# Shifted-window attention block with layer norms and GELU MLP

A Trainium2 kernel in raw Bass, and a series of changes to it. Each change is traced through the code, then its result is given.

The kernel handles 32 images in 8 groups of four, with 16 slots per group and four more in the last; each slot takes one quad through scores, softmax, transpose and the product with the values, at staggered lags. GpSimd centres, subtracts the maximum and forms the inverse deviations, ACT takes squares, exponentials and PSUM copies, DVE takes sums, normalisation and residual adds, PE fills two shared `work` banks by a static task list, and the sync engine moves data by DMA. The first layer norm of the next group runs inside the slots of the current one, in the places that `LN_SLOTS` gives. A closing loop of 32 pieces, the first of them begun in the last group, runs the second layer norm and the MLP, reusing the PSUM banks of the attention phase. Order between engines comes from counting semaphores whose thresholds are mostly computed from group, slot and piece.

## The inputs

The reference program's inputs, by name, type and shape:

~~~text
x: float32 [32, 32, 32, 64]
L0_conv_ln1_g: float32 [64]
L0_conv_ln1_b: float32 [64]
L0_conv_qkv_w: float32 [64, 192]
L0_conv_qkv_b: float32 [192]
L0_conv_proj_w: float32 [64, 64]
L0_conv_proj_b: float32 [64]
L0_conv_rpb: float32 [225, 4]
L0_conv_ln2_g: float32 [64]
L0_conv_ln2_b: float32 [64]
L0_conv_fc1_w: float32 [64, 256]
L0_conv_fc1_b: float32 [256]
L0_conv_fc2_w: float32 [256, 64]
L0_conv_fc2_b: float32 [64]
~~~

## The kernel

This version passes the check below. Parts that the changes do not touch are left out, as marked.

~~~python
from contextlib import ExitStack
import numpy as np
import concourse.bass as bass
from concourse import mybir
F32, F32R, I32 = mybir.dt.float32, mybir.dt.float32r, mybir.dt.int32
ACT = mybir.ActivationFunctionType
ALU = mybir.AluOpType
AXX = mybir.AxisListType.X
P = 128
BATCH, SIDE, C = 32, 32, 64
WIN, SHIFT, HEADS = 8, 4, 4
HD = C // HEADS
N = WIN * WIN
FF = 4 * C
GI = P // SIDE
GROUPS = BATCH // GI
ROW = SIDE * C
PIECE = WIN * C
PIECES = ROW // PIECE
QUADS = (SIDE // WIN) * GI
BANK = 512
IMG = 4 * P
EPS = 1e-5
NEG = -1e9
UPPER = -(1 << 12)
def rel_pos_index():
    at = np.stack(np.meshgrid(np.arange(WIN), np.arange(WIN), indexing="ij")).reshape(2, -1)
    rel = (at[:, :, None] - at[:, None, :]).transpose(1, 2, 0) + (WIN - 1)
    return rel[..., 0] * (2 * WIN - 1) + rel[..., 1]
# ... lines 30 to 43 left out
TR_LAG, PV_LAG, TAIL = 2, 3, 4
LN_SLOTS = {"sum": (0, 0, 1, 1), "centre": (1, 2, 3, 4), "square": (3, 4, 5, 6),
            "square_sum": (4, 5, 6, 7), "rstd": (5, 6, 7, 8), "scale": (8, 9, 10, 11)}
def ln_pieces(stage, s):
    return [i for i, at in enumerate(LN_SLOTS[stage]) if at == s]
def group_slots(last):
    return range(QUADS + TAIL if last else QUADS)
def at_lag(g, s, lag, first, last):
    q = s - lag
    if (q < 0 and first) or q >= QUADS:
        return None
    return q % QUADS, QUADS * g + q + 1
def count_of(g, s, lag):
    return (QUADS // 2) * g + (s - lag) // 2 + 1
def bank_tasks(first, last):
    k = QUADS // GI
    tasks = [(0, "K", 1), (1, "Q", 1), (3, "V", 1), (k, "K", 2), (k + 1, "Q", 2), (k + 3, "V", 2),
             (2 * k, "K", 3), (2 * k, "Q", 3), (2 * k + 3, "V", 3)]
    if not first:
        tasks += [(PV_LAG + j, "Y", j) for j in range(4)]
    if not last:
        tasks += [(2 * k + 3, "XT", 0), (3 * k, "XT", 1), (3 * k, "XT", 2), (3 * k + 1, "XT", 3),
                  (3 * k + 1, "K", GI), (3 * k + 2, "Q", GI), (3 * k + 3, "V", GI)]
    else:
        tasks += [(QUADS + 3, "Y", 4 + j) for j in range(4)]
    return sorted(tasks, key=lambda task: task[0])
FIRST_TASKS = [("XT", 0), ("XT", 1), ("XT", 2), ("XT", 3), ("K", 0), ("Q", 0), ("V", 0)]
GROUP_TASKS = len(bank_tasks(False, False))
BEFORE_GROUP_1 = len(FIRST_TASKS) + len(bank_tasks(True, False))
ALL_TASKS = BEFORE_GROUP_1 + (GROUPS - 2) * GROUP_TASKS + len(bank_tasks(False, True))
assert GROUP_TASKS % 2 == 0
def place(task, groups=0):
    return task % 2, GROUP_TASKS // 2 * groups + task // 2
def tasks_of(g, first, last):
    start, groups = (len(FIRST_TASKS), 0) if first else (BEFORE_GROUP_1, g - 1)
    return [(s, kind, i, *place(start + t, groups))
            for t, (s, kind, i) in enumerate(bank_tasks(first, last))]
def places(g, first, last):
    if first:
        found = {task: place(t) for t, task in enumerate(FIRST_TASKS)}
    else:
        found = {(kind, i % GI): place(BEFORE_GROUP_1 - GROUP_TASKS + t, g - 1)
                 for t, (_, kind, i) in enumerate(bank_tasks(False, False)) if i == GI}
    return found | {(kind, i): (b, n) for _, kind, i, b, n in tasks_of(g, first, last)}
def over_groups(engine, group):
    group(0, 0, True, False)
    with engine.Fori(0, GROUPS // 2 - 1) as k:
        for par in (1, 0):
            group(2 * k + 2 - par, par, False, False)
    group(GROUPS - 1, 1, False, True)
PARAM_COLUMNS = [("wqkv", 3 * P), ("gain", 2), ("shift", 2), ("bqkv", 3), ("bf1", 2), ("bproj", C),
                 ("bf2", 1), ("rpb", HEADS * N), ("mask", 2 * P), ("wproj", P), ("w1", 2 * P),
                 ("w2", 2 * C), ("proj", C)]
def build(nc, x_d, params_d, out_d):
    with ExitStack() as ctx:
        def sb(name, *shape, dtype=F32):
            return ctx.enter_context(nc.sbuf_tensor(name, [P, *shape], dtype))
        def sem(name):
            return ctx.enter_context(nc.semaphore(name))
        bank = [ctx.enter_context(nc.psum_tensor(f"bank{i}", [P, BANK], F32)) for i in range(8)]
# ... lines 104 to 118 left out
        stat_sum = sb("stat_sum", SIDE)
        stat_mean = sb("stat_mean", SIDE)
        stat_sq = sb("stat_sq", SIDE)
        stat_var = sb("stat_var", SIDE)
        stat_rstd = sb("stat_rstd", SIDE)
        keys_mask = sb("keys_mask", 2 * HEADS)
        minus_half = sb("minus_half", SIDE)
        one_over_c = sb("one_over_c", SIDE)
        eps = sb("eps", SIDE)
        inverse = [sb(f"inverse{i}", 2 * HEADS) for i in range(4)]
        ident = sb("ident", P)
        v_bias = sb("v_bias", P)
        y_bias = sb("y_bias", C)
        bias = [sb(f"bias{i}", BANK) for i in range(2)]
        params = sb("params", sum(width for _, width in PARAM_COLUMNS))
        def param(name):
            at = 0
            for other, width in PARAM_COLUMNS:
                if other == name:
                    return params[:, at:at + width]
                at += width
# ... lines 140 to 158 left out
        work = bank[6:8]
        xT2_bank, fc1_bank, fc2_bank, y2_bank = bank[0:2], bank[2:6], bank[6], bank[7]
        x_loaded, params_in = sem("x_loaded"), sem("params_in")
        pool_ready, zeroed = sem("pool_ready"), sem("zeroed")
        params_ready, bias_made = sem("params_ready"), sem("bias_made")
        y_bias_summed, y_bias_made = sem("y_bias_summed"), sem("y_bias_made")
        w1_ready, biases_summed, keys_mask_made = (sem(k) for k in ("w1_ready", "biases_summed",
                                                                  "keys_mask_made"))
        scores_ready = [sem(f"scores_ready{i}") for i in range(2)]
        scores_taken = [sem(f"scores_taken{i}") for i in range(2)]
        negmax_ready = sem("negmax_ready")
        shifted = sem("shifted")
        probs_ready = sem("probs_ready")
        sum_ready, inverse_ready = sem("sum_ready"), sem("inverse_ready")
# ... lines 173 to 190 left out
        xn_v = xn[:, :].rearrange("q (p c w f) -> q p c w f", p=2, c=WIN, w=2)
        def first_half(G, i):
            before = (i - 1) % PIECES
            return (xn_v[:, before // 2, SHIFT:WIN, before % 2, :],
                    x[:, bass.ds(G * ROW + i * PIECE, SHIFT * C)], i * WIN, SHIFT)
        def second_half(G, i):
            return (xn_v[:, i // 2, 0:SHIFT, i % 2, :],
                    x[:, bass.ds(G * ROW + i * PIECE + SHIFT * C, SHIFT * C)], i * WIN + SHIFT, SHIFT)
        COPIES = SIDE // WIN * 2
        KX_DMAS = 2 * HEADS
        KEYS_BY_ACT = 3
        S = GROUPS * PIECES
        block = ctx.enter_context(nc.Block())
        def rows_of(group_dma, g):
            for a in range(GI):
                for r0, r1, s0 in ((0, SIDE - SHIFT, SHIFT), (SIDE - SHIFT, SIDE, 0)):
                    hbm = group_dma[bass.ds(g * GI + a, 1), s0:s0 + r1 - r0]
                    yield (x[SIDE * a + r0:SIDE * a + r1, bass.ds(g * ROW, ROW)],
                           hbm.rearrange("o r c f -> (o r) (c f)"))
        @block.sync
        def _(sp):
            def load(g):
                for dst, src in rows_of(x_d, g):
                    sp.dma_start(dst, src).then_inc(x_loaded, 16)
            def spread_keys(par):
                for j in range(2 * HEADS):
                    rows = slice(HD * j, HD * (j + 1))
                    sp.dma_start(kX[par][rows, j, :], kT[par][rows, :]).then_inc(kX_loaded[par], 16)
            sp.dma_start(params[:, :], params_d).then_inc(params_in, 16)
            load(0)
            sp.wait_ge(x_loaded, 16 * COPIES)
            load(1)
            sp.wait_ge(zeroed, 2)
            def group(g, first, last, load_ahead):
                for s, kind, i, b, before in tasks_of(g, first, last):
                    if kind == "K":
                        sp.wait_ge(work_taken[b], before + 1)
                        spread_keys(i % 2)
                        if i == 1 and load_ahead:
                            sp.wait_ge(x_loaded, 16 * COPIES * (g + 2))
                            load(g + 2)
            group(0, True, False, True)
            with sp.Fori(1, GROUPS - 2) as g:
                group(g, False, False, True)
            group(GROUPS - 2, False, False, False)
            group(GROUPS - 1, False, True, False)
            with sp.Fori(0, GROUPS) as g:
                sp.wait_ge(out_ready, PIECES * g + PIECES)
                for src, dst in rows_of(out_d, g):
                    sp.dma_start(dst, src).then_inc(stored, 16)
            sp.wait_ge(stored, 16 * COPIES * GROUPS)
        @block.gpsimd
        def _(pool):
# ... lines 244 to 252 left out
            def mean(n, u, cols):
                pool.wait_ge(ln_sum, u)
                nc.gpsimd.tensor_tensor(stat_mean[:, cols], stat_sum[:, cols], one_over_c[:, cols],
                                        ALU.mult).then_inc(ln_mean, 1)
                pool.wait_ge(ln_mean, n + 1)
            def rstd(n, u, cols):
                pool.wait_ge(ln_sq, u)
                nc.gpsimd.tensor_tensor(stat_var[:, cols], stat_sq[:, cols], eps[:, cols], ALU.add)\
                  .then_inc(ln_var, 1)
                pool.wait_ge(ln_var, n + 1)
                nc.gpsimd.tensor_tensor(stat_rstd[:, cols], stat_var[:, cols], minus_half[:, cols],
                                        ALU.pow).then_inc(ln_rstd, 1)
                pool.wait_ge(ln_rstd, n + 1)
            def centre(dst, src, c0, n):
                m = stat_mean[:, c0:c0 + n].unsqueeze(2).to_broadcast([P, n, C])
                return nc.gpsimd.tensor_tensor(dst, src.rearrange("q (a f) -> q a f", f=C), m, ALU.add)
            def scale(j):
                chunk = xn[:, j * PIECE:(j + 1) * PIECE].rearrange("q (a f) -> q a f", f=C)
                r = stat_rstd[:, j * WIN:(j + 1) * WIN].unsqueeze(2).to_broadcast([P, WIN, C])
                nc.gpsimd.tensor_tensor(chunk, chunk, r, ALU.mult).then_inc(xn_ready, 1)
            def centre_piece(G, i):
                centre(*first_half(G, i))
                centre(*second_half(G, i)).then_inc(ln_centred, 1)
            def centre2(s, r):
                cols = slice(r * WIN, (r + 1) * WIN)
                mean(GROUPS + s, S + s + 1, cols)
                if not isinstance(s, int) or s >= 4:
                    pool.wait_ge(parts_ready, s - 3)
                centre(xn[:, r * PIECE:(r + 1) * PIECE].rearrange("q (a f) -> q a f", f=C),
                       x[:, bass.ds(s * PIECE, PIECE)], r * WIN, WIN).then_inc(ln_centred, 1)
            def chunk_cols(j):
                return slice(j * WIN, (j + 1) * WIN)
            every = slice(0, SIDE)
            mean(0, PIECES, every)
            centre_piece(0, 0)
            centre(*first_half(0, 1)).then_inc(ln_centred, 1)
            for j in range(PIECES):
                rstd(j, j + 1, chunk_cols(j))
            def add_y_bias(g, i):
                piece = x[:, bass.ds(g * ROW + i * PIECE, PIECE)].rearrange("q (a f) -> q a f", f=C)
                nc.gpsimd.tensor_tensor(piece, piece, y_bias[:, :].unsqueeze(1)
                                        .to_broadcast([P, WIN, C]), ALU.add)
            def group(g, par, first, last):
                for s in range(QUADS):
                    if s >= QUADS - PIECES:
                        if first and s == QUADS - PIECES:
                            pool.wait_ge(y_bias_made, 1)
                        add_y_bias(g, s - (QUADS - PIECES))
                    pool.wait_ge(negmax_ready, QUADS * g + s + 1)
                    top = negmax[s % 4][:, :].unsqueeze(2).to_broadcast([P, 8, N])
                    e = probs[s % 4][:, :].rearrange("q (a m) -> q a m", m=N)
                    nc.gpsimd.tensor_tensor(e, e, top, ALU.add).then_inc(shifted, 1)
                    u = PIECES * (g + 1)
                    for i in ln_pieces("centre", s):
                        if last:
                            centre2(i, i)
                            continue
                        if i == 0:
                            mean(g + 1, u + PIECES, every)
                        centre_piece(g + 1, i)
                    for j in ln_pieces("rstd", s):
                        rstd(u + j, u + j + 1, chunk_cols(j))
                    for j in ln_pieces("scale", s):
                        scale(j)
            over_groups(pool, group)
            def scale2(s, r):
                rstd(S + s, S + s + 1, chunk_cols(r))
                scale(r)
            for s in range(4):
                if s >= 2:
                    scale2(s + 2, (s + 2) % 4)
                centre2(s + 4, s)
            with pool.Fori(1, S // 4 - 1) as k:
                for d in range(4):
                    scale2(4 * k + d + 2, (d + 2) % 4)
                    centre2(4 * k + d + 4, d)
            for s in range(S - 4, S - 2):
                scale2(s + 2, (s + 2) % 4)
        @block.vector
        def _(dve):
            def row_sum(src, cols, n, u):
                if not isinstance(n, int) or n:
                    dve.wait_ge(ln_mean, n)
                nc.vector.tensor_reduce(stat_sum[:, cols], src.rearrange("q (a f) -> q a f", f=C), AXX,
                                        ALU.add, negate=True).then_inc(ln_sum, 1)
            def square_sum(j, r, u):
                dve.wait_ge(ln_squares, u + 1)
                nc.vector.tensor_reduce(stat_sq[:, r * WIN:(r + 1) * WIN],
                                        squares[j % 2][:, :].rearrange("q (a f) -> q a f", f=C),
                                        AXX, ALU.add).then_inc(ln_sq, 1)
            nc.vector.memset(vX[0][:, :, :], 0.0)
            nc.vector.memset(vX[1][:, :, :], 0.0).then_inc(zeroed, 1)
            for b in range(2):
                dve.sem_inc(scores_taken[b], 1)
# ... lines 347 to 351 left out
            for half, i in ((second_half, 1), (first_half, 2), (second_half, 2), (first_half, 3),
# ... lines 353 to 357 left out
                if half == second_half and i > 1:
                    done.then_inc(ln_centred, 1)
            dve.wait_ge(params_in, 16)
            for t in range(3):
                last = nc.vector.tensor_scalar(wqkv[:, t, :], wraw[:, t, :], gain[:, 0:1], None,
                                               ALU.mult)
            last.then_inc(params_ready, 1)
            for j in range(PIECES):
                square_sum(j, j, j)
            dve.wait_ge(pool_ready, 2)
            nc.vector.tensor_reduce(keys_mask[:, :], ident[:, :].rearrange("q (j d) -> q j d", d=HD),
                                    AXX, ALU.add).then_inc(keys_mask_made, 1)
            dve.wait_ge(y_bias_summed, 1)
            nc.vector.tensor_tensor(y_bias[:, :], outs[1][:, 0:C], bproj[:, :], ALU.add)\
              .then_inc(y_bias_made, 1)
            for j in range(PIECES):
                dve.wait_ge(ln_rstd, j + 1)
                chunk = xn[:, j * PIECE:(j + 1) * PIECE].rearrange("q (a f) -> q a f", f=C)
                r = stat_rstd[:, j * WIN:(j + 1) * WIN].unsqueeze(2).to_broadcast([P, WIN, C])
                nc.vector.tensor_tensor(chunk, chunk, r, ALU.mult).then_inc(xn_ready, 1)
                if j >= 2:
                    continue
                r = rpb[:, :].rearrange("q (h m) -> q h m", h=HEADS).unsqueeze(2)\
                    .to_broadcast([P, HEADS, 2, N])
                m = mask[:, j * P:(j + 1) * P].rearrange("q (p m) -> q p m", p=2).unsqueeze(1)\
                    .to_broadcast([P, HEADS, 2, N])
                nc.vector.tensor_tensor(bias[j][:, :].rearrange("q (h p m) -> q h p m", h=HEADS, p=2),
                                        r, m, ALU.add).then_inc(bias_made, 1)
            dve.wait_ge(keys_mask_made, 1)
            b, before = places(0, True, False)["K", 0]
            dve.wait_ge(work_taken[b], before + 1)
            for j in range(KEYS_BY_ACT, 2 * HEADS):
                nc.vector.tensor_scalar(kX[0][:, j, :], kT[0][:, :], keys_mask[:, j:j + 1], None,
                                        ALU.mult).then_inc(kX_loaded[0], 16)
            nc.vector.tensor_scalar(w1[:, :], w1raw[:, :], gain[:, 1:2], None, ALU.mult)\
              .then_inc(w1_ready, 1)
            dve.wait_ge(w1_ready, 1)
            nc.vector.tensor_scalar(w1_upper[:, :].bitcast(I32), w1[:, :].bitcast(I32), UPPER, None,
                                    ALU.bitwise_and).then_inc(w1_ready, 1)
            dve.wait_ge(w1_ready, 2)
            nc.vector.tensor_copy(w1_hi[:, :], w1_upper[:, :])
            nc.vector.tensor_tensor(w1_lo[:, :], w1[:, :], w1_upper[:, :], ALU.subtract)\
              .then_inc(w1_ready, 1)
            dve.wait_ge(bias_made, 2)
            def sum2(s, r):
                row_sum(x[:, bass.ds(s * PIECE, PIECE)], slice(r * WIN, (r + 1) * WIN),
                        GROUPS + (s - 3 if not isinstance(s, int) or s > 3 else 0), S + s)
            def split(s, r, par):
                dve.wait_ge(xn_ready, S + s + 1)
                if not isinstance(s, int) or s >= 2:
                    dve.wait_ge(xT2_ready[1], s - 1)
                chunk = xn[:, r * PIECE:(r + 1) * PIECE].rearrange("q (a f) -> q a f", f=C)
                hi, lo = parts[par][:, :, 0, :], parts[par][:, :, 1, :]
                nc.vector.tensor_scalar(hi.bitcast(I32), chunk.bitcast(I32), UPPER, None,
                                        ALU.bitwise_and).then_inc(hi_ready, 1)
                dve.wait_ge(hi_ready, s + 1)
                nc.vector.tensor_tensor(lo, chunk, hi, ALU.subtract).then_inc(parts_ready, 1)
            def copy_xT2(s, par):
                dve.wait_ge(xT2_ready[0], s + 1)
                nc.vector.tensor_copy(xT2[par][:, 0, :], xT2_bank[0][:, :]).then_inc(xT2_copied[0], 1)
            def group(g, par, first, last):
                tasks = tasks_of(g, first, last)
                for s in group_slots(last):
# ... lines 421 to 444 left out
                    if at := at_lag(g, s, PV_LAG, first, last):
# ... lines 446 to 453 left out
                        nc.vector.tensor_tensor(dst, o, r, ALU.mult)\
                          .then_inc(outs_taken[b], 1)
                    if at := at_lag(g, s, 1, first, last):
                        q, n = at
# ... lines 458 to 463 left out
                            continue
                        if i == 0:
                            dve.wait_ge(x_loaded, 16 * COPIES * (g + 2))
                        row_sum(x[:, bass.ds((g + 1) * ROW + i * PIECE, PIECE)],
                                slice(i * WIN, (i + 1) * WIN), g + 1, PIECES * (g + 1) + i)
                    for j in ln_pieces("square_sum", s):
                        square_sum(j, j, PIECES * (g + 1) + j)
                    for ts, kind, j, b, fill in tasks:
                        if ts != s or kind != "Y":
                            continue
                        dve.wait_ge(work_ready[b], fill + 1)
                        G = g if j >= 4 else g - 1
                        j %= 4
                        w, c0 = j // 2, (j % 2) * SHIFT
                        src = work[b][:, :].rearrange("q (c p f) -> q c p f", c=4, p=2)
                        if (w, c0) != (1, SHIFT):
# ... lines 480 to 482 left out
                            nc.vector.tensor_tensor(dst, src, dst, ALU.add)\
                              .then_inc(work_taken[b], 1)
                            continue
                        for p, col in ((0, 2 * WIN), (1, 0)):
                            dst = x[:, bass.ds(G * ROW + col * C, SHIFT * C)]\
                                .rearrange("q (c f) -> q c f", f=C)
                            done = nc.vector.tensor_tensor(dst, src[:, :, p, :], dst, ALU.add)
                        done.then_inc(work_taken[b], 1)
            over_groups(dve, group)
            for b in range(2):
                dve.wait_ge(work_taken[b], (ALL_TASKS + 1 - b) // 2)
            def step(s, d, sums, copy, squares_sum, halves, add):
                par = d % 2
                if sums:
                    sum2(s + 4, d)
                if copy:
                    copy_xT2(s + 1, 1 - par)
                if squares_sum:
                    square_sum((d + 3) % 4, (d + 3) % 4, S + s + 3)
                if halves:
                    split(s + 2, (d + 2) % 4, par)
                if add:
                    dve.wait_ge(y2_ready, s - 1)
                    dst = x[:, bass.ds((s - 2) * PIECE, PIECE)]
                    nc.vector.tensor_tensor(dst, y2_bank[:, :], dst, ALU.add).then_inc(out_ready, 1)
            for s in range(4):
                step(s, s, True, True, s >= 1, True, s >= 2)
            with dve.Fori(1, S // 4 - 1) as k:
                for d in range(4):
                    step(4 * k + d, d, True, True, True, True, True)
            for s in range(S - 4, S + 2):
                step(s, s % 4, False, s + 1 < S, s + 3 < S, s + 2 < S, True)
        @block.scalar
        def _(act):
            def square(j, r, u, centred_u):
                act.wait_ge(ln_centred, centred_u)
                if not isinstance(u, int) or u >= 2:
                    act.wait_ge(ln_sq, u - 1)
                nc.scalar.activation(squares[j % 2][:, :], xn[:, r * PIECE:(r + 1) * PIECE], ACT.Square,
                                     scale=float(C) ** -0.5).then_inc(ln_squares, 1)
            def take(kind, i, b, fill):
                act.wait_ge(work_ready[b], fill + 1)
                src, par = work[b], i % 2
                if kind == "XT":
                    p, c0 = i // 2, i % 2 * 4
                    dst = xT[:, :].rearrange("q (i p r c) -> q p c i r", p=2, r=WIN, c=WIN)
                    done = nc.scalar.activation(
                        dst[:, p, c0:c0 + 4],
                        src[:, :].rearrange("q (c i r) -> q c i r", c=4, r=WIN), ACT.Copy)
                elif kind == "Q":
                    done = nc.scalar.activation(qT[par][:, :], src[:, :], ACT.Identity,
                                                bias=bqkv[:, 0:1], scale=float(HD) ** -0.5)
                elif kind == "K":
                    done = nc.scalar.activation(kT[par][:, :], src[:, :], ACT.Identity,
                                                bias=bqkv[:, 1:2])
                elif kind == "V":
                    for p in range(2):
                        half = slice(N * p, N * (p + 1))
                        done = nc.scalar.activation(
                            vX[par][half, :, HD * p:HD * (p + 1)],
                            src[half, :].rearrange("q (a d) -> q a d", d=HD), ACT.Copy)
                done.then_inc(work_taken[b], 1)
            act.wait_ge(biases_summed, 1)
            scale = float(HD) ** -0.5
            nc.scalar.activation(bqkv[:, 1:2], bank[0][:, 1:2], ACT.Copy).then_inc(params_ready, 1)
            nc.scalar.activation(v_bias[:, :], bank[0][:, 2:3].to_broadcast([P, P]), ACT.Copy)\
              .then_inc(params_ready, 1)
            nc.scalar.activation(bqkv[:, 0:1], bank[0][:, 0:1], ACT.Copy, scale=scale)\
              .then_inc(params_ready, 1)
            nc.scalar.activation(bf1[:, :], bank[0][:, 3:5], ACT.Copy).then_inc(params_ready, 1)
            for j in range(PIECES):
                square(j, j, j, PIECES)
            for t, (kind, i) in enumerate(FIRST_TASKS):
                b, before = place(t)
                take(kind, i, b, before)
                if kind == "K":
                    act.wait_ge(keys_mask_made, 1)
                    act.wait_ge(work_taken[b], before + 1)
                    for j in range(KEYS_BY_ACT):
                        nc.scalar.activation(kX[0][:, j, :], kT[0][:, :], ACT.Copy,
                                             scale=keys_mask[:, j:j + 1]).then_inc(kX_loaded[0], 16)
            def square2(s, r):
                square(r, r, S + s, S + s + 1)
            def copy_xT2(s, par):
                act.wait_ge(xT2_ready[1], s + 1)
                nc.scalar.activation(xT2[par][:, 1, :], xT2_bank[1][:, :], ACT.Copy)\
                  .then_inc(xT2_copied[1], 1)
            def group(g, par, first, last):
                tasks = tasks_of(g, first, last)
                for s in group_slots(last):
                    if last and s == QUADS + 2:
                        copy_xT2(0, 0)
                    for ts, kind, i, b, fill in tasks:
                        if ts == s and kind != "Y":
                            take(kind, i, b, fill)
                    if at := at_lag(g, s, 1, first, last):
                        q, n = at
                        act.wait_ge(shifted, n)
                        nc.scalar.activation(probs[q % 4][:, :], probs[q % 4][:, :], ACT.Exp)\
                          .then_inc(probs_ready, 1)
                    if at := at_lag(g, s, TR_LAG, first, last):
                        q, n = at
                        b = q % 2
                        act.wait_ge(trans_ready[b], count_of(g, s, TR_LAG))
                        nc.scalar.activation(probsT[b][:, :], trans[b][:, :], ACT.Copy)\
                          .then_inc(trans_copied[b], 1)
                        act.wait_ge(inverse_ready, n)
                        nc.scalar.activation(recip[q % 4][:, :].rearrange("q (a d) -> q a d", d=HD),
                                             inverse[q % 4][:, :].unsqueeze(2)
                                             .to_broadcast([P, 2 * HEADS, HD]), ACT.Copy)\
                          .then_inc(recip_ready, 1)
                    if at := at_lag(g, s, PV_LAG, first, last):
                        b = at[0] % 2
                        act.wait_ge(outs_ready[b], count_of(g, s, PV_LAG))
                        nc.scalar.activation(rT[b][:, :], outs[b][:, P:2 * P], ACT.Copy)\
                          .then_inc(rT_copied[b], 1)
                    for j in ln_pieces("square", s):
                        if last:
                            square2(j, j)
                            continue
                        square(j, j, PIECES * (g + 1) + j,
                               PIECES * (g + 1) + (PIECES if j == 3 else j + 2))
            over_groups(act, group)
            def step(s, d, hid, copy, ahead, out):
                par = d % 2
                if hid:
                    for j in range(4):
                        act.wait_ge(fc1_ready, 4 * s + j + 1)
                        nc.scalar.activation(hidden[par][:, j, :], fc1_bank[j][:, :],
                                             ACT.Gelu_apprx_tanh, bias=bf1[:, j % 2:j % 2 + 1])\
                          .then_inc(gelu_done, 1)
                if copy:
                    copy_xT2(s + 1, 1 - par)
                if ahead:
                    square2(s + 3, (d + 3) % 4)
                if out:
                    act.wait_ge(fc2_ready, s)
                    nc.scalar.activation(y2T[1 - par][:, :], fc2_bank[:, :], ACT.Identity,
                                         bias=bf2[:, 0:1]).then_inc(y2T_copied, 1)
            for s in range(4):
                step(s, s, True, True, s >= 1, s >= 1)
            with act.Fori(1, S // 4 - 1) as k:
                for d in range(4):
                    step(4 * k + d, d, True, True, True, True)
            for s in range(S - 4, S + 1):
                step(s, s % 4, s < S, s + 1 < S, s + 3 < S, True)
        @block.tensor
        def _(pe):
            def mm(out, lhsT, rhs, start=True, stop=True):
                return nc.tensor.matmul(out, lhsT, rhs, start=start, stop=stop)
            def fill(kind, i, b, before, group_par=0):
                if not isinstance(before, int) or before:
                    pe.wait_ge(work_taken[b], before)
                out = work[b]
                if kind == "XT":
                    for k in range(4):
                        jj = 4 * i + k
                        done = nc.tensor.transpose(out[:, k * P:(k + 1) * P],
                                                   xn[:, jj * P:(jj + 1) * P], ident[:, :])
                elif kind in ("Q", "K"):
                    done = mm(out[:, :], wqkv[:, "QKV".index(kind), :],
                              xT[:, i % GI * IMG:(i % GI + 1) * IMG])
                elif kind == "V":
                    for k in range(4):
                        at = i % GI * IMG + k * P
                        done = mm(out[:, k * P:(k + 1) * P], xT[:, at:at + P], wqkv[:, 2, :])
                elif kind == "Y":
                    for k in range(4):
                        jj = 4 * (i % 4) + k
                        done = mm(out[:, k * P:(k + 1) * P], oT[group_par][:, jj * P:(jj + 1) * P],
                                  wproj[:, :])
                done.then_inc(work_ready[b], 1)
            pe.wait_ge(params_in, 16)
            pe.wait_ge(pool_ready, 2)
            for t in range(3):
                mm(bank[0][:, t:t + 1], wraw[:, t, :], shift[:, 0:1], stop=False)
                mm(bank[0][:, t:t + 1], ident[:, :], bqkv_raw[:, t:t + 1], start=False)
            for t in range(2):
                mm(bank[0][:, 3 + t:4 + t], w1raw[0:C, t * P:(t + 1) * P], shift[0:C, 1:2], stop=False)
                done = mm(bank[0][:, 3 + t:4 + t], ident[:, :], bf1_raw[:, t:t + 1], start=False)
            done.then_inc(biases_summed, 1)
            def warm(n):
                for _ in range(n):
                    mm(trans[0][:, :], ident[:, :], params[:, 0:BANK])
            pe.wait_ge(params_ready, 5)
            mm(outs[1][:, 0:C], v_bias[:, :], proj[:, :]).then_inc(y_bias_summed, 1)
            for t, (kind, i) in enumerate(FIRST_TASKS):
                if kind == "K":
                    pe.wait_ge(work_taken[1], t // 2)
                if kind == "XT":
                    warm(2 if i == 0 else 1)
                    pe.wait_ge(xn_ready, i + 1)
                fill(kind, i, *place(t))
            pe.wait_ge(zeroed, 2)
            pe.wait_ge(y_bias_made, 1)
            def transpose_parts(s, par):
                pe.wait_ge(parts_ready, s + 1)
                for w in range(2):
                    if not isinstance(s, int) or s:
                        pe.wait_ge(xT2_copied[w], s)
                    for k in range(4):
                        done = nc.tensor.transpose(
                            xT2_bank[w][:, k * P:(k + 1) * P],
                            xT[:, (8 * par + 2 * k + w) * P:(8 * par + 2 * k + w + 1) * P],
                            ident[:, :])
                    done.then_inc(xT2_ready[w], 1)
            def fc1(s, par):
                for j in range(4):
                    w, half = j // 2, j % 2
                    if half == 0:
                        pe.wait_ge(xT2_copied[w], s + 1)
                    if not isinstance(s, int) or s:
                        pe.wait_ge(gelu_done, 4 * s + j - 3)
                    cols = slice(half * P, (half + 1) * P)
                    mm(fc1_bank[j][:, :], w1_hi[:, cols], xT2[par][:, w, :], stop=False)
                    mm(fc1_bank[j][:, :], w1_lo[:, cols], xT2[par][:, w, :], start=False)\
                        .then_inc(fc1_ready, 1)
            def group(g, par, first, last):
                tasks = tasks_of(g, first, last)
                at_place = places(g, first, last)
                def copied(kind, i):
                    b, before = at_place[kind, i]
                    pe.wait_ge(work_taken[b], before + 1)
                for s in group_slots(last):
                    if last and s == QUADS + 1:
                        for b in range(2):
                            pe.wait_ge(scores_taken[b], (QUADS // 2) * GROUPS + 1)
                        transpose_parts(0, 0)
                    if last and s == QUADS + 3:
                        for b in range(2):
                            pe.wait_ge(trans_copied[b], (QUADS // 2) * GROUPS)
                            pe.wait_ge(outs_taken[b], (QUADS // 2) * GROUPS + 1)
                        pe.wait_ge(w1_ready, 3)
                        fc1(0, 0)
                    if s < QUADS:
                        image, wi = divmod(s, 4)
                        two, b, before = image % 2, s % 2, (QUADS // 2) * g + s // 2
                        if wi == 0:
                            pe.wait_ge(kX_loaded[two], 16 * KX_DMAS * (2 * g + image // 2 + 1))
                            copied("Q", image)
                        pe.wait_ge(scores_taken[b], before + 1)
                        for p in range(2):
                            at = wi * P + p * N
                            for w in range(2):
                                out = scores[b][w * N:(w + 1) * N, :]\
                                    .rearrange("q (h p m) -> q p h m", h=HEADS, p=2)[:, p]
                                done = mm(out, qT[two][:, at:at + N],
                                          kX[two][:, HEADS * w:HEADS * (w + 1), at:at + N])
                        done.then_inc(scores_ready[b], 1)
                    for ts, kind, i, b, before in tasks:
                        if ts != s or kind == "Y":
# ... lines 734 to 737 left out
                        if kind == "XT":
                            pe.wait_ge(xn_ready, PIECES * (g + 1) + i + 1)
                        fill(kind, i, b, before)
                    if at := at_lag(g, s, TR_LAG, first, last):
# ... lines 742 to 748 left out
                    if at := at_lag(g, s, PV_LAG, first, last):
# ... lines 750 to 752 left out
                        if wi == 0:
                            copied("V", image)
                        pe.wait_ge(trans_copied[b], count)
                        pe.wait_ge(outs_taken[b], count)
                        for w in range(2):
                            for h in range(HEADS):
# ... lines 759 to 764 left out
                    for ts, kind, i, b, before in tasks:
                        if ts != s or kind != "Y":
                            continue
                        if i % 4 == 0:
                            for o in range(2):
                                pe.wait_ge(outs_taken[o], (QUADS // 2) * (g + i // 4) + 1)
                        fill(kind, i, b, before, par if i >= 4 else 1 - par)
            over_groups(pe, group)
            for b in range(2):
                pe.wait_ge(work_taken[b], (ALL_TASKS + 1 - b) // 2)
            def step(s, par, f1, xt, f2, y):
                if f1:
                    fc1(s, par)
                if xt:
                    transpose_parts(s + 1, 1 - par)
                if f2:
                    pe.wait_ge(gelu_done, 4 * s)
                    if not isinstance(s, int) or s >= 2:
                        pe.wait_ge(y2T_copied, s - 1)
                    for half in range(2):
                        for w in range(2):
                            done = mm(fc2_bank[C * w:C * (w + 1), :], w2[:, half, :],
                                      hidden[1 - par][:, 2 * w + half, :], start=half == 0,
                                      stop=half == 1)
                    done.then_inc(fc2_ready, 1)
                if y:
                    pe.wait_ge(y2T_copied, s - 1)
                    if not isinstance(s, int) or s >= 3:
                        pe.wait_ge(out_ready, s - 2)
                    for k in range(4):
                        done = nc.tensor.transpose(y2_bank[:, k * P:(k + 1) * P],
                                                   y2T[par][:, k * P:(k + 1) * P], ident[:, :])
                    done.then_inc(y2_ready, 1)
            for s in range(4):
                step(s, s % 2, s >= 1, True, s >= 1, s >= 2)
            with pe.Fori(1, S // 4 - 1) as k:
                for d in range(4):
                    step(4 * k + d, d % 2, True, True, True, True)
            for s in range(S - 4, S + 2):
                step(s, s % 2, s < S, s + 1 < S, s <= S, True)
def pack_params(ln1_g, ln1_b, qkv_w, qkv_b, proj_w, proj_b, rpb, ln2_g, ln2_b, fc1_w, fc1_b, fc2_w,
                fc2_b):
    def twice(a):
        return np.concatenate([a, a])
# ... lines 809 to 813 left out
    columns = {
# ... lines 815 to 818 left out
        "bproj": np.tile(proj_b, (P, 1)), "bf2": twice(fc2_b[:, None]),
# ... lines 820 to 823 left out
def kernel(**inputs):
# ... lines 825 to 830 left out
    x_d = nc.dram_tensor("in_x", x.shape, F32, kind="ExternalInput").ap()
    params_d = nc.dram_tensor("in_params", params.shape, F32, kind="ExternalInput").ap()
    out_d = nc.dram_tensor("out", x.shape, F32, kind="ExternalOutput").ap()
# ... lines 834 to 837 left out
~~~

## The check

Each version is built for the chip and then run in the instruction-level simulator with its race detector on. The run must end, and the outputs must be finite and agree with the reference within bounds. A version can fail by a data race (a PSUM bank conflict among them), a semaphore race, a deadlock, NaN or inf, wrong values, a read of memory that it has not written, or a refusal by the build. The simulator fills memory that was never written with NaN and refuses most reads of bytes that still belong to an earlier tile.

## Change 1, to the kernel above

~~~diff
--- before.py
+++ after.py
@@ -467,7 +467,8 @@
                         row_sum(x[:, bass.ds((g + 1) * ROW + i * PIECE, PIECE)],
                                 slice(i * WIN, (i + 1) * WIN), g + 1, PIECES * (g + 1) + i)
                     for j in ln_pieces("square_sum", s):
-                        square_sum(j, j, PIECES * (g + 1) + j)
+                        if not last or j < 2:
+                            square_sum(j, j, PIECES * (g + 1) + j)
                     for ts, kind, j, b, fill in tasks:
                         if ts != s or kind != "Y":
                             continue
@@ -491,27 +492,26 @@
             over_groups(dve, group)
             for b in range(2):
                 dve.wait_ge(work_taken[b], (ALL_TASKS + 1 - b) // 2)
-            def step(s, d, sums, copy, squares_sum, halves, add):
-                par = d % 2
-                if sums:
+            def step(s, par, d, copy, add, ahead):
+                if ahead >= 4:
                     sum2(s + 4, d)
                 if copy:
                     copy_xT2(s + 1, 1 - par)
-                if squares_sum:
+                if ahead >= 3:
                     square_sum((d + 3) % 4, (d + 3) % 4, S + s + 3)
-                if halves:
+                if ahead >= 2:
                     split(s + 2, (d + 2) % 4, par)
                 if add:
                     dve.wait_ge(y2_ready, s - 1)
                     dst = x[:, bass.ds((s - 2) * PIECE, PIECE)]
                     nc.vector.tensor_tensor(dst, y2_bank[:, :], dst, ALU.add).then_inc(out_ready, 1)
-            for s in range(4):
-                step(s, s, True, True, s >= 1, True, s >= 2)
+            for s in range(-1, 4):
+                step(s, s % 2, s % 4, s >= 0, s >= 2, 4)
             with dve.Fori(1, S // 4 - 1) as k:
                 for d in range(4):
-                    step(4 * k + d, d, True, True, True, True, True)
+                    step(4 * k + d, d % 2, d, True, True, 4)
             for s in range(S - 4, S + 2):
-                step(s, s % 4, False, s + 1 < S, s + 3 < S, s + 2 < S, True)
+                step(s, s % 2, s % 4, s + 1 < S, True, S - 1 - s)
         @block.scalar
         def _(act):
             def square(j, r, u, centred_u):
~~~

The vector engine leaves `square_sum` for pieces 2 and 3 out of the last group, and its closing `step` loop starts at -1 with one `ahead` argument replacing three flags. Two things are to be checked: whether the `ln_sq` counts awaited by `rstd` in the last group arrive without depending on later `shifted` increments, and whether `step` at -1 keeps `ln_sum` and `parts_ready` matched to their pieces.

`LN_SLOTS` puts `rstd` of piece 2 in slot 7, where GpSimd, with `u` = 32, awaits `ln_sq` at 35. DVE gives `ln_sq` 4 increments before the groups, 28 in groups 0 to 6 and now 2 in the last, so it stops at 34. GpSimd parks there with `shifted` at 120, since slot 8's increment comes later in its order.

ACT in slot 9 awaits `shifted` at 121, so `probs_ready` stays at 120 and `trans_copied` goes no higher than 60 and 59. PE awaits `trans_copied[b]` at 64 in slot `QUADS + 3`, before "Y" fills 4 to 7. DVE awaits `work_ready[b]` of those fills before it can leave the group, and the missing `square_sum` of piece 2 lies behind them, in `step` at -1. The circle is closed.

`step` at -1 also calls `sum2(3, 3)`. `centre2(3, 3)` in slot 4 awaits `ln_sum` at 36, so the last group already sums piece 3; the repeat makes 37, which `centre2(4, 0)` takes for piece 4. The kernel's closing loop began with the split of piece 2, so `split(1, 1, 1)` is likewise a repeat and raises `parts_ready` once too often. These faults lie behind the stalled group and are never reached.

Verdict: it deadlocks.

Result: the version deadlocked.

~~~text
DeadlockException: Deadlock detected!
simulate(): machine quiescent with 39 timeline(s) still parked — deadlock:
  core 0 I-2136: parked on SemWait { wait: SyncWait { sync_type: semaphore, id: 117, ant_name: Some("probs_ready"), wait_mode: sem_ge_imm, wait_value: Some(121), wait_reg: None }, receive_overhead_ns: 7 }
  core 0 I-2138: parked on DeviceAcquire { device: Engine { engine: DVE, component: WAIT_STAGE }, role: OTHER, parts: DeviceParts { mask: 65535, mode: 0 } }
  core 0 I-2140: parked on DeviceAcquire { device: Engine { engine: DVE, component: WAIT_STAGE }, role: OTHER, parts: DeviceParts { mask: 65535, mode: 0 } }
  core 0 I-2142: parked on DeviceAcquire { device: Engine { engine: DVE, component: WAIT_STAGE }, role: OTHER, parts: DeviceParts { mask: 65535, mode: 0 } }
[cut]
~~~

## Change 2, to the kernel above

~~~diff
--- before.py
+++ after.py
@@ -284,8 +284,8 @@
                 return slice(j * WIN, (j + 1) * WIN)
             every = slice(0, SIDE)
             mean(0, PIECES, every)
-            centre_piece(0, 0)
-            centre(*first_half(0, 1)).then_inc(ln_centred, 1)
+            for i in range(PIECES):
+                centre_piece(0, i)
             for j in range(PIECES):
                 rstd(j, j + 1, chunk_cols(j))
             def add_y_bias(g, i):
@@ -305,23 +305,27 @@
                     u = PIECES * (g + 1)
                     for i in ln_pieces("centre", s):
                         if last:
-                            centre2(i, i)
+                            if i < 3:
+                                centre2(i, i)
                             continue
                         if i == 0:
                             mean(g + 1, u + PIECES, every)
                         centre_piece(g + 1, i)
                     for j in ln_pieces("rstd", s):
-                        rstd(u + j, u + j + 1, chunk_cols(j))
+                        if not last:
+                            rstd(u + j, u + j + 1, chunk_cols(j))
+                        elif j == 0:
+                            rstd(u, u + 1, chunk_cols(0))
                     for j in ln_pieces("scale", s):
-                        scale(j)
+                        if not last or j == 0:
+                            scale(j)
             over_groups(pool, group)
             def scale2(s, r):
                 rstd(S + s, S + s + 1, chunk_cols(r))
                 scale(r)
-            for s in range(4):
-                if s >= 2:
-                    scale2(s + 2, (s + 2) % 4)
-                centre2(s + 4, s)
+            for s in range(-1, 4):
+                scale2(s + 2, (s + 2) % 4)
+                centre2(s + 4, (s + 4) % 4)
             with pool.Fori(1, S // 4 - 1) as k:
                 for d in range(4):
                     scale2(4 * k + d + 2, (d + 2) % 4)
~~~

GpSimd now centres all four pieces of the first group, and defers `centre2` of piece 3 and the scaling of pieces 1 to 3 past the last group. Two things are to be checked: whether each part of `xn` in the first group has one writer and `ln_centred` counts each piece once, and whether `square2(3, 3)` can get its `ln_centred` count without blocking work that `centre2(3, 3)` follows.

GpSimd's `centre_piece(0, 1)` writes `second_half(0, 1)`, which is `xn_v[:, 0, 0:SHIFT, 1, :]`. The untouched DVE loop begins with `(second_half, 1)` and writes the same elements of `xn`. DVE increments only under `i > 1`, so this half signals nothing, and GpSimd's printed waits before its own write are those inside `mean(0, PIECES, every)`, on `ln_sum` and `ln_mean`. The two writes of one region are unordered: a data race on `xn`.

Both writes store the same sums, but the counts do harm too. `ln_centred` now gets 4 increments from GpSimd besides DVE's. Three from GpSimd and one from DVE's `(second_half, 2)` meet ACT's wait for `PIECES` while the second half of piece 3 is unwritten. GpSimd's racing write carries its second increment, so it is met before the count can reach 4.

`square2(3, 3)` awaits `ln_centred` at 36. The first group gives at least 5, groups 0 to 6 give 28 and the last gives 3 from `centre2`, so the wait passes before `centre2(3, 3)`: no block, but an uncentred piece is squared.

Verdict: it fails with a data race.

Result: the version failed with a data race.

~~~text
RaceCondition: Single-core race (core 0)
WRITE(xn) without proper synchronization with prior op WRITE(xn) which is DVE instruction #7, but this WRITE is only synchronized with DVE instructions through #6.
Prior Instruction I-1168 : DVE TensorTensor wait:S[ln_mean]>=1 out=[dt.float32@xn_set+64:[[2048, 128], [128, 4], [1, 64]]] in=[dt.float32@x_set+768:[[16384, 128], [1, 256]], dt.float32@stat_mean_set+12:[[32, 128], [1, 4], [0, 64]]] op=AluOpType.add 
Current Instruction I-459 :  PL TensorTensor out=[dt.float32@xn_set+64:[[2048, 128], [128, 4], [1, 64]]] in=[dt.float32@x_set+768:[[16384, 128], [1, 256]], dt.float32@stat_mean_set+12:[[32, 128], [1, 4], [0, 64]]] op=AluOpType.add  update:S[ln_centred]++1
~~~

## Change 3, to the kernel above

~~~diff
--- before.py
+++ after.py
@@ -122,6 +122,7 @@
         stat_var = sb("stat_var", SIDE)
         stat_rstd = sb("stat_rstd", SIDE)
         keys_mask = sb("keys_mask", 2 * HEADS)
+        keys_bias = sb("keys_bias", 2 * HEADS)
         minus_half = sb("minus_half", SIDE)
         one_over_c = sb("one_over_c", SIDE)
         eps = sb("eps", SIDE)
@@ -162,8 +163,7 @@
         pool_ready, zeroed = sem("pool_ready"), sem("zeroed")
         params_ready, bias_made = sem("params_ready"), sem("bias_made")
         y_bias_summed, y_bias_made = sem("y_bias_summed"), sem("y_bias_made")
-        w1_ready, biases_summed, keys_mask_made = (sem(k) for k in ("w1_ready", "biases_summed",
-                                                                  "keys_mask_made"))
+        w1_ready, biases_summed, keys_ready = sem("w1_ready"), sem("biases_summed"), sem("keys_ready")
         scores_ready = [sem(f"scores_ready{i}") for i in range(2)]
         scores_taken = [sem(f"scores_taken{i}") for i in range(2)]
         negmax_ready = sem("negmax_ready")
@@ -198,7 +198,6 @@
                     x[:, bass.ds(G * ROW + i * PIECE + SHIFT * C, SHIFT * C)], i * WIN + SHIFT, SHIFT)
         COPIES = SIDE // WIN * 2
         KX_DMAS = 2 * HEADS
-        KEYS_BY_ACT = 3
         S = GROUPS * PIECES
         block = ctx.enter_context(nc.Block())
         def rows_of(group_dma, g):
@@ -366,7 +365,11 @@
                 square_sum(j, j, j)
             dve.wait_ge(pool_ready, 2)
             nc.vector.tensor_reduce(keys_mask[:, :], ident[:, :].rearrange("q (j d) -> q j d", d=HD),
-                                    AXX, ALU.add).then_inc(keys_mask_made, 1)
+                                    AXX, ALU.add).then_inc(keys_ready, 1)
+            dve.wait_ge(keys_ready, 1)
+            dve.wait_ge(params_ready, 5)
+            nc.vector.tensor_scalar(keys_bias[:, :], keys_mask[:, :], bqkv[:, 1:2], None, ALU.mult)\
+              .then_inc(keys_ready, 1)
             dve.wait_ge(y_bias_summed, 1)
             nc.vector.tensor_tensor(y_bias[:, :], outs[1][:, 0:C], bproj[:, :], ALU.add)\
               .then_inc(y_bias_made, 1)
@@ -383,12 +386,12 @@
                     .to_broadcast([P, HEADS, 2, N])
                 nc.vector.tensor_tensor(bias[j][:, :].rearrange("q (h p m) -> q h p m", h=HEADS, p=2),
                                         r, m, ALU.add).then_inc(bias_made, 1)
-            dve.wait_ge(keys_mask_made, 1)
             b, before = places(0, True, False)["K", 0]
-            dve.wait_ge(work_taken[b], before + 1)
-            for j in range(KEYS_BY_ACT, 2 * HEADS):
-                nc.vector.tensor_scalar(kX[0][:, j, :], kT[0][:, :], keys_mask[:, j:j + 1], None,
-                                        ALU.mult).then_inc(kX_loaded[0], 16)
+            dve.wait_ge(work_ready[b], before + 1)
+            for j in range(HEADS, 2 * HEADS):
+                nc.vector.tensor_scalar(kX[0][:, j, :], work[b][:, :], keys_mask[:, j:j + 1],
+                                        keys_bias[:, j:j + 1], ALU.mult, ALU.add)\
+                  .then_inc(kX_loaded[0], 16)
             nc.vector.tensor_scalar(w1[:, :], w1raw[:, :], gain[:, 1:2], None, ALU.mult)\
               .then_inc(w1_ready, 1)
             dve.wait_ge(w1_ready, 1)
@@ -554,13 +557,16 @@
                 square(j, j, j, PIECES)
             for t, (kind, i) in enumerate(FIRST_TASKS):
                 b, before = place(t)
-                take(kind, i, b, before)
-                if kind == "K":
-                    act.wait_ge(keys_mask_made, 1)
-                    act.wait_ge(work_taken[b], before + 1)
-                    for j in range(KEYS_BY_ACT):
-                        nc.scalar.activation(kX[0][:, j, :], kT[0][:, :], ACT.Copy,
-                                             scale=keys_mask[:, j:j + 1]).then_inc(kX_loaded[0], 16)
+                if kind != "K":
+                    take(kind, i, b, before)
+                    continue
+                act.wait_ge(keys_ready, 2)
+                act.wait_ge(work_ready[b], before + 1)
+                for j in range(HEADS):
+                    nc.scalar.activation(kX[0][:, j, :], work[b][:, :], ACT.Identity,
+                                         bias=keys_bias[:, j:j + 1], scale=keys_mask[:, j:j + 1])\
+                      .then_inc(kX_loaded[0], 16)
+                act.sem_inc(work_taken[b], 1)
             def square2(s, r):
                 square(r, r, S + s, S + s + 1)
             def copy_xT2(s, par):
@@ -669,6 +675,8 @@
             for t, (kind, i) in enumerate(FIRST_TASKS):
                 if kind == "K":
                     pe.wait_ge(work_taken[1], t // 2)
+                if kind == "V":
+                    pe.wait_ge(kX_loaded[0], 16 * KX_DMAS)
                 if kind == "XT":
                     warm(2 if i == 0 else 1)
                     pe.wait_ge(xn_ready, i + 1)
~~~

The first `kX[0]` is computed directly from `work[b]` by the scalar and vector engines, four slices each, with a new `keys_bias` instead of through `kT[0]`. Two things are to be checked: whether both engines may read `work[b]` side by side and finish before the "V" fill rewrites it, and whether every read of `keys_bias`, the vector engine's own included, is ordered after its write.

`("K", 0)` is task 4 of `FIRST_TASKS`, so `place` gives `b` = 0 and `before` = 2, and `work[0]` is `bank[6]`. ACT awaits `work_ready[b]` at 3 and then reads `work[b][:, :]` four times. DVE awaits the same `work_ready[b]` at 3 and reads the same columns on all 128 partitions four times. No wait of either engine before its own reads names an increment that follows the other's reads.

The Trainium skill's PSUM page says that two engines on one bank and quadrant collide, reads against reads included, and that the hardware does not arbitrate. ACT and DVE share bank 6 in all four quadrants with nothing between them. The rewrite by "V" is in order: PE awaits `kX_loaded[0]` at 128, which is the eight increments of 16.

`keys_bias` is written after `params_ready` reaches 5, and ACT awaits `keys_ready` at 2. DVE's own reads follow `work_ready[0]` at 3, which PE gives after `xn_ready` reaches 4, from DVE instructions later than the write. That place holds; the reads of bank 6 do not.

Verdict: it fails with a data race.

Result: the version failed with a data race.

~~~text
PsumBankConflict: PSUM bank conflict (core 0): DVE READ(bank6) and the earlier Activation READ(bank6) both use PSUM bank 6, partitions 0-31, and nothing orders them: the earlier instruction is Activation instruction #13 and engine DVE is only synchronized with Activation instructions through #12. Two engines may not access one 2048-byte PSUM bank within the same 32-partition quadrant at the same time, reads included and whether or not their bytes overlap (here partitions 0-127 on Activation and 0-127 on DVE): the bank is one single-ported RAM per partition and the hardware does not arbitrate. On trn2 the NEFF runs to completion and NRT reports TRAINIUM_NC_ERROR_TYPE_PSUM_COLLISION (NRT_EXEC_COMPLETED_WITH_ERR, code 1004), a colliding read can return corrupted data and a colliding Activation or DVE write is mostly dropped; measured for every pairing of a PE write, an Activation read or write and a DVE read or write in one block, clean across quadrants and across banks. Order the two with a semaphore wait, or put them on different banks. (neuron-cc's scheduler fences such pairs, in a pass concourse does not run; Tile serializes the accesses to each PSUM bank.)
[cut]
~~~

## Change 4, to the kernel above

~~~diff
--- before.py
+++ after.py
@@ -686,17 +686,6 @@
                             xT[:, (8 * par + 2 * k + w) * P:(8 * par + 2 * k + w + 1) * P],
                             ident[:, :])
                     done.then_inc(xT2_ready[w], 1)
-            def fc1(s, par):
-                for j in range(4):
-                    w, half = j // 2, j % 2
-                    if half == 0:
-                        pe.wait_ge(xT2_copied[w], s + 1)
-                    if not isinstance(s, int) or s:
-                        pe.wait_ge(gelu_done, 4 * s + j - 3)
-                    cols = slice(half * P, (half + 1) * P)
-                    mm(fc1_bank[j][:, :], w1_hi[:, cols], xT2[par][:, w, :], stop=False)
-                    mm(fc1_bank[j][:, :], w1_lo[:, cols], xT2[par][:, w, :], start=False)\
-                        .then_inc(fc1_ready, 1)
             def group(g, par, first, last):
                 tasks = tasks_of(g, first, last)
                 at_place = places(g, first, last)
@@ -708,12 +697,6 @@
                         for b in range(2):
                             pe.wait_ge(scores_taken[b], (QUADS // 2) * GROUPS + 1)
                         transpose_parts(0, 0)
-                    if last and s == QUADS + 3:
-                        for b in range(2):
-                            pe.wait_ge(trans_copied[b], (QUADS // 2) * GROUPS)
-                            pe.wait_ge(outs_taken[b], (QUADS // 2) * GROUPS + 1)
-                        pe.wait_ge(w1_ready, 3)
-                        fc1(0, 0)
                     if s < QUADS:
                         image, wi = divmod(s, 4)
                         two, b, before = image % 2, s % 2, (QUADS // 2) * g + s // 2
@@ -771,10 +754,22 @@
                         fill(kind, i, b, before, par if i >= 4 else 1 - par)
             over_groups(pe, group)
             for b in range(2):
+                pe.wait_ge(trans_copied[b], (QUADS // 2) * GROUPS)
+                pe.wait_ge(outs_taken[b], (QUADS // 2) * GROUPS + 1)
                 pe.wait_ge(work_taken[b], (ALL_TASKS + 1 - b) // 2)
+            pe.wait_ge(w1_ready, 3)
             def step(s, par, f1, xt, f2, y):
                 if f1:
-                    fc1(s, par)
+                    for j in range(4):
+                        w, half = j // 2, j % 2
+                        if half == 0:
+                            pe.wait_ge(xT2_copied[w], s + 1)
+                        if not isinstance(s, int) or s:
+                            pe.wait_ge(gelu_done, 4 * s + j - 3)
+                        cols = slice(half * P, (half + 1) * P)
+                        mm(fc1_bank[j][:, :], w1_hi[:, cols], xT2[par][:, w, :], stop=False)
+                        mm(fc1_bank[j][:, :], w1_lo[:, cols], xT2[par][:, w, :], start=False)\
+                            .then_inc(fc1_ready, 1)
                 if xt:
                     transpose_parts(s + 1, 1 - par)
                 if f2:
@@ -796,7 +791,7 @@
                                                    y2T[par][:, k * P:(k + 1) * P], ident[:, :])
                     done.then_inc(y2_ready, 1)
             for s in range(4):
-                step(s, s % 2, s >= 1, True, s >= 1, s >= 2)
+                step(s, s % 2, True, True, s >= 1, s >= 2)
             with pe.Fori(1, S // 4 - 1) as k:
                 for d in range(4):
                     step(4 * k + d, d % 2, True, True, True, True)
~~~

The tensor engine's first `fc1` pass moves from slot `QUADS + 3` of the last group into `step` at 0, and its waits move to just before the closing loop. Two things are to be checked: whether the first writes to `fc1_bank` follow the last reads of `trans` and `outs`, and whether the `work_taken` counts awaited before them can be reached without any `fc1_ready` increment.

ACT's copies out of `trans[b]` carry `trans_copied[b]`, one per quad of that parity: 8 in each of 8 groups, 64. DVE's multiply that consumes `o` carries `outs_taken[b]`. The unchanged kernel awaits the same two values before the same first writes, and DVE's multiply awaits `rT_copied[b]` first, so that count also covers ACT's copy from `outs[b]` into `rT[b]`. The new lines before `def step` await `trans_copied[b]` at 64 and `outs_taken[b]` at 65, both parities, and the first `fc1_bank` matmul comes later in PE's order. The 65 is also what the "Y" fill in slot 19 awaits, so it is reached before PE leaves the group. The writes follow the reads.

`ALL_TASKS` is 23 + 6 * 20 + 17 = 160, so each `work_taken[b]` is awaited at 80. The last tasks are "Y" 6 and 7, with fill index 79 in banks 0 and 1. PE fills them in slot 19, and DVE's adds raise both counts to 80. ACT's `take` calls all lie in its set-up and in group slots, and ACT awaits `fc1_ready` only under `hid` in its own `step`, after the group. No increment of `work_taken` depends on it.

`w1_ready` gets its three DVE increments before the groups. `step` at 0 now has `f1` true, so piece 0 still gives `fc1_ready` four increments, once.

Verdict: it passes the check.

Result: the version passed the check.
